# A change to a kernel

A Trainium2 kernel in raw Bass. Each change is traced through the code before it is run; then its result is given, and at the end why.

## The inputs

From the reference program:

~~~python
kernel_name = 'mk_audio_tower_d1_tok_audfeat512_r4_ddf76b'
~~~

The reference program's inputs, by name, type and shape:

~~~text
x: float32 [128, 750, 64]
L0_tok_w_off: float32 [32, 64, 16]
L0_tok_b_off: float32 [32]
L0_tok_w_def: float32 [128, 64, 16]
L0_tok_b_def: float32 [128]
L0_tok_cls_token: float32 [1, 1, 128]
L0_attn_Wq: float32 [128, 128]
L0_attn_Wk: float32 [128, 128]
L0_attn_Wv: float32 [128, 128]
L0_attn_W1: float32 [16, 256]
L0_attn_b1: float32 [16]
L0_attn_W2: float32 [1, 16]
L0_attn_b2: float32 [1]
L0_ffn_gate_w: float32 [8, 128]
L0_ffn_w1: float32 [8, 128, 128]
L0_ffn_b1: float32 [8, 128]
L0_ffn_w2: float32 [8, 128, 128]
L0_ffn_b2: float32 [8, 128]
L0_ffn_sw1: float32 [128, 128]
L0_ffn_sb1: float32 [128]
L0_ffn_sw2: float32 [128, 128]
L0_ffn_sb2: float32 [128]
~~~

## The kernel

This version passes the check below. Parts that the changes do not touch are left out, as marked.

~~~python
import concourse.bass as bass
from concourse import mybir
from contextlib import ExitStack
B, L, C = 128, 750, 64
K = 16
W = L // K
D = 128
S = W + 1
NB = 8
GB = 6
UNITS = B // NB
FULLER = (0, 4, 8, 12)
LP = 768
WP = LP // K
NG = 4
BP = NB // 2
GP = GB // 2
WG = WP // 16
NBLK = BP * WG
GBLK = GP * WG
XCOLS = 32 * NBLK
GCOLS = 32 * GBLK
TOK = GCOLS + 2 * W
COLS = NB * S
KP = K // 2
CH = LP // 128
HW = W * NG
RCOLS = 32 * WG
H = 16
E = 8
RT = 94
RN = COLS // RT
OBLK = -(-COLS // 32)
OLAST = COLS - 32 * (OBLK - 1)
QG = 6
QH = 4 * QG
EPS = 1e-5
ROUND = 8388608.0
TINY = 2.0 ** -126
CONSTS = [
# ... lines 41 to 48 left out
NFIRST = 7
AHEAD = {"m": 0, "e": 0, "r": -1, "f": -2, "g": -2, "d": -2, "c": 1, "b": 1, "n": 1, "h": 2, "k": 1, "a": 3, "p": 3,
         "q": 3, "y": 3, "t": 4, "x": 4}
SHIFTED = {
# ... lines 53 to 57 left out
ORDER = {
# ... lines 59 to 66 left out
ORDERS = {}
def wait(eng, sem, n):
    if isinstance(n, int) and n <= 0:
        return
    eng.wait_ge(sem, n)
class Chain:
    def __init__(self, eng, sem):
        self.eng, self.sem, self.n = eng, sem, 0
    def __call__(self, ins):
        ins.then_inc(self.sem, 1)
        self.n += 1
        self.eng.wait_ge(self.sem, self.n)
def audio_tower(nc, x, consts, rows, pw, pwx, est, out):
    fp32, bf16, i32 = mybir.dt.float32, mybir.dt.bfloat16, mybir.dt.int32
    ALU, ACT, AX = mybir.AluOpType, mybir.ActivationFunctionType, mybir.AxisListType
    ctx = ExitStack()
    with ctx:
        def sb(name, shape, dt=fp32):
            return ctx.enter_context(nc.sbuf_tensor(name, shape, dt))
        def sem(name):
            return ctx.enter_context(nc.semaphore(name))
        TH = sb("TH", [128, S, S])
        THf = TH[:, :, :].rearrange("p k q -> p (k q)")
        staged = {"sel": THf[0:72, 0:E * 128], "b2rep": THf[0:72, E * 128:E * 128 + 128]}
        b2r = THf[0:72, E * 128 + 128:E * 128 + 256]
        cs = {name: staged[name] if name in staged else sb("c_" + name, shape) for name, shape in CONSTS}
        ident, center = cs["ident"], cs["center"]
        wof = cs["wof"][:, :].rearrange("p (k o) -> p k o", o=32)
        wdef = cs["wdef"][:, :].rearrange("p (k d) -> p k d", d=D)
        w1e = cs["w1e"][:, :].rearrange("p (e f) -> p e f", f=128)
        w2e = cs["w2e"][:, :].rearrange("p (e f) -> p e f", f=128)
        base = cs["base"][:, :].rearrange("p (t n) -> p t n", n=4)
        identb = sb("identb", [128, 128], bf16)
        selb = sb("selb", [72, E, 128], bf16)
        b2t = [sb(f"b2t{i}", [72, 128], bf16) for i in range(3)]
        b2s = sb("b2s", [72, 128], bf16)
        spread = sb("spread", [128, 128])
        mean1 = sb("mean1", [128, 1])
        tables = sb("tables", [128, 1])
        scoreB = sb("scoreB", [128, 128])
        w1pad = sb("w1pad", [128, 2, 2, 32])
        w2blk = sb("w2blk", [128, 32])
        pe_b = sb("pe_b", [128, S])
        cls_pe = sb("cls_pe", [128, 1])
        xt = sb("xt", [128, NBLK, 4 * C])
        XT = sb("XT", [128, KP, XCOLS])
        off4 = sb("off4", [128, XCOLS])
        rowx, roww = (off4[:, 2 * RCOLS * i:2 * RCOLS * i + 2 * RCOLS].rearrange("p (e c) -> p e c", c=RCOLS) for i in range(2))
        offT = sb("offT", [128, NBLK, 32])
        px = sb("px", [128, GBLK, 4])
# ... lines 117 to 122 left out
        G = [sb(f"G{p}", [128, GBLK * 4, 2 * C]) for p in range(2)]
        VAL = sb("VAL", [128, WG * 4, C])
        VT = sb("VT", [128, KP, GCOLS + 2 * W])
        PXB = [sb(f"PXB{p}", [128, NG * WP * 8]) for p in range(2)]
        WYB = [sb(f"WYB{p}", [128, WP * 8]) for p in range(2)]
        XN = [sb(f"XN{p}", [128, 2, CH * C]) for p in range(2)]
        HT = [sb(f"HT{p}", [128, CH // 2, NG, HW]) for p in range(2)]
        h0 = [sb(f"h0{p}", [128, NB, S]) for p in range(2)]
        SQHC = sb("SQHC", [128, 2 * COLS])
        SQ = [SQHC[:, 0:COLS], sb("SQ1", [128, COLS])[:, :]]
        HC = [SQHC[:, COLS:2 * COLS], sb("HC1", [128, COLS])[:, :]]
        EST = SQHC[:, 0:2 * QG * S].rearrange("p (a n) -> p a n", a=2)
        Z = sb("Z", [128, NB, 64])
        XNE = sb("XNE", [128, 2, CH * C])
        PXE = sb("PXE", [128, NG * WP * 8])
        WYE = sb("WYE", [128, WP * 8])
        Z2 = [sb(f"Z2{p}", [128, COLS]) for p in range(2)]
        var = sb("var", [RT, RN])
        nt_ = sb("nt_", [RT, RN])
        ry = sb("ry", [RT, RN])
        ishift = sb("ishift", [RT, RN], i32)
        diag = [sb(f"diag{i}", [RT, RN, RT]) for i in range(2)]
        Y = sb("Y", [128, NB, S])
        V = sb("V", [128, NB // 2, 128])
        hq = sb("hq", [128, S])
        SC = sb("SC", [S, NB, 64])
        smx = sb("smx", [S, NB])
        ssum = sb("ssum", [S, NB])
        sinv = sb("sinv", [S, NB])
        PT = sb("PT", [128, NB // 2, 2 * S])
        h1 = [sb(f"h1{p}", [128, COLS]) for p in range(2)]
        lg = sb("lg", [RT, RN, E])
        eg = sb("eg", [RT, RN, E])
        gmx = sb("gmx", [RT, RN])
# ... lines 157 to 167 left out
        HS = sb("HS", [128, 32 * OBLK])
        HE = [sb(f"HE{i}", [128, COLS]) for i in range(4)]
        GE = [sb(f"GE{i}", [128, COLS]) for i in range(4)]
        h2 = HS
        OUTS = [sb(f"OUTS{p}", [128, OBLK, 32]) for p in range(2)]
        bank = [ctx.enter_context(nc.psum_tensor(f"bank{i}", [128, 512], fp32)) for i in range(8)]
        bank3b = bank[3][:, :].bitcast(bf16)
        awp = bank[1][:, 384:384 + GBLK * 8].rearrange("p (k s) -> p k s", s=2)
        HCB, LNB = (6, 5), (7, 5)
        def cols(t):
            return bank[t][:, 0:COLS]
        const_in, zeroed, psum_zeroed, setup_psum, setup_mats, dve_consts = (
# ... lines 180 to 185 left out
        gathered = [[sem(f"gathered{p}{j}") for j in range(GP)] for p in range(2)]
        xn_in, px_in, wy_in, out_done = ([sem(f"{n}{p}") for p in range(2)] for n in ("xn_in", "px_in", "wy_in", "out_done"))
        pw_out = sem("pw_out")
        x_turned, off_full, off_ready, ot_full, ot_read, idx_ready, pw_ready, rest_ready, e_ready = (
            sem(n) for n in ("x_turned", "off_full", "off_ready", "ot_full", "ot_read", "idx_ready", "pw_ready", "rest_ready", "e_ready"))
        nw_abs, e_abs = sem("nw_abs"), sem("e_abs")
        rowx_ready, roww_abs = sem("rowx_ready"), sem("roww_abs")
        off_first, off_first_ready, ot_first, ot_first_read, idx_first = (
            sem(n) for n in ("off_first", "off_first_ready", "ot_first", "ot_first_read", "idx_first"))
        g_free, vt_ready, tok_full, h0_ready = (sem(n) for n in ("g_free", "vt_ready", "tok_full", "h0_ready"))
        abs_ready, hat_ready, dense_full, dense_read = (
            sem(n) for n in ("abs_ready", "hat_ready", "dense_full", "dense_read"))
        hc_full, sq_ready, hc_ready, var_full, diag_ready, rstd_full, z_ready = (
            [sem(f"{n}{i}") for i in range(2)] for n in ("hc_full", "sq_ready", "hc_ready", "var_full", "diag_ready", "rstd_full", "z_ready"))
        hqk_full, y_full, y_ready, v_full, v_ready, add_ready, th_ready = (
            sem(n) for n in ("hqk_full", "y_full", "y_ready", "v_full", "v_ready", "add_ready", "th_ready"))
        s_full, sc_ready, exp_ready, p_ready, pt_full, pt_ready, av_full, h1_ready = (
            sem(n) for n in ("s_full", "sc_ready", "exp_ready", "p_ready", "pt_full",
                             "pt_ready", "av_full", "h1_ready"))
        gl_full, lg_ready, gexp_ready, c_ready, ct_full, ct_ready = (
            sem(n) for n in ("gl_full", "lg_ready", "gexp_ready", "c_ready", "ct_full", "ct_ready"))
        up_full, he_ready, cb_full, ge_ready, down_done, yacc_full, h2_ready, outs_ready = (
            sem(n) for n in ("up_full", "he_ready", "cb_full", "ge_ready", "down_done", "yacc_full", "h2_ready",
                             "outs_ready"))
        passed = sem("passed")
        dve_chain, act_chain = sem("dve_chain"), sem("act_chain")
        def load_first(eng, parts):
            for bp in parts:
                src = x[bass.ds(2 * bp, 2), :].rearrange("b (t w g n) -> g w b t n", t=WG, w=16, g=NG)
                for g in range(NG):
                    eng.dma_start(xt[32 * g:32 * g + 32, WG * bp:WG * bp + WG, :], src[g]).then_inc(x_in[bp], 16)
        def fuller_before(u):
            return sum(f < u for f in FULLER)
        def dense_before(u):
            return 2 * u + 2 * fuller_before(u)
        def later(u):
            return WG if u == 0 else 0
        def steps(engine, pieces, first, last):
            for s in range(first, last):
                for name in ORDERS.get(s, ORDER)[engine]:
                    u = s + SHIFTED[engine].get(name, AHEAD[name[0]])
                    if name in pieces and 0 <= u < UNITS:
                        pieces[name](u // 2, u % 2)
        block = ctx.enter_context(nc.Block())
        @block.sync
        def _(sp):
            def load_x(m, h):
                u = 2 * m + h
                for bp in range(BP):
                    if not (isinstance(m, int) and u == 0):
                        sp.wait_ge(x_turned, 4 * (u - 1) + bp + 1)
                    src = x[bass.ds(NB * u + 2 * bp, 2), :].rearrange(
                        "b (t w g n) -> g w b t n", t=WG, w=16, g=NG)
                    for g in range(NG):
                        sp.dma_start(xt[32 * g:32 * g + 32, WG * bp:WG * bp + WG, :], src[g]).then_inc(x_in[bp], 16)
            def next_x(m, h):
                if not (isinstance(m, int) and 2 * m + h < 1):
                    load_x(m, h)
# ... lines 244 to 258 left out
            def spread_positions(m, h):
                u = 2 * m + h
                sp.wait_ge(pw_out, 8 * 16 * (u + 1))
                sp.dma_start(PXB[h][:, :], pw[bass.ds(u, 1), 1].broadcast_to([128, NG * WP * 8])).then_inc(px_in[h], 16)
                wy = pw[bass.ds(u, 1), 0].rearrange("a (g n) -> g a n", g=NG)
                for g in range(NG):
                    sp.dma_start(WYB[h][32 * g:32 * g + 32, :], wy[g].broadcast_to([32, WP * 8])).then_inc(wy_in[h], 16)
                if u in FULLER:
                    v = fuller_before(u)
                    sp.wait_ge(pwx_out, 8 * 16 * (v + 1))
                    if v:
                        sp.wait_ge(dense_read, dense_before(FULLER[v - 1] + 1))
                    sp.dma_start(PXE[:, :], pwx[v:v + 1, 1].broadcast_to([128, NG * WP * 8])).then_inc(pxx_in, 16)
                    wy = pwx[v:v + 1, 0].rearrange("a (g n) -> g a n", g=NG)
                    for g in range(NG):
                        sp.dma_start(WYE[32 * g:32 * g + 32, :], wy[g].broadcast_to([32, WP * 8])).then_inc(wyx_in, 16)
            def load_rows(m, h):
                u = 2 * m + h
                if not (isinstance(m, int) and m == 0):
                    sp.wait_ge(dense_read, dense_before(u - 1))
                sp.dma_start(XN[h][:, :, :], x[bass.ds(NB * u + GB, 2), :].rearrange(
                    "b (p n) -> p b n", p=128)).then_inc(xn_in[h], 16)
                if u in FULLER:
                    v = fuller_before(u)
                    if v:
                        sp.wait_ge(dense_read, dense_before(FULLER[v - 1] + 1))
                    sp.dma_start(XNE[:, :, :], x[NB * u + GB - 2:NB * u + GB, :].rearrange(
                        "b (p n) -> p b n", p=128)).then_inc(xnx_in, 16)
            def write_estimate(a):
                def piece(m, h):
                    u = 2 * m + h
                    sp.wait_ge(est_ready, 2 * u + a + 1)
                    dst = est[bass.ds(u, 1), a].rearrange("u g p k -> p (u g) k")
                    sp.dma_start(dst, EST[0:128:4, a, :].rearrange("p (g k) -> p g k", k=S)).then_inc(est_out, 16)
                return piece
            def read_estimate(m, h):
                u = 2 * m + h
                src = est[bass.ds(u, 1)].rearrange("u a g (j b) k -> (u a g j) (b k)", j=4)
                sp.wait_ge(est_out, 2 * 16 * (u + 1))
                sp.dma_start(SC[:, :, 0:S], src[0:S, 0:COLS].rearrange("q (b k) -> q b k", k=S)).then_inc(est_in, 16)
            def store(m, h):
                u = 2 * m + h
                sp.wait_ge(outs_ready, u + 1)
                dst = out[bass.ds(COLS * u, 32 * (OBLK - 1)), :].rearrange("(k i) (g j) -> g i k j", i=32, g=4)
                end = out[bass.ds(COLS * u + 32 * (OBLK - 1), OLAST), :].rearrange("i (g j) -> g i j", g=4)
                for g in range(4):
                    sp.dma_start(dst[g], OUTS[h][32 * g:32 * g + 32, 0:OBLK - 1, :]).then_inc(out_done[h], 16)
                    sp.dma_start(end[g], OUTS[h][32 * g:32 * g + OLAST, OBLK - 1, :]).then_inc(out_done[h], 16)
# ... lines 307 to 314 left out
        @block.gpsimd
        def _(pool):
            for name, _s in CONSTS[1:NFIRST]:
                pool.dma_start(cs[name][:, :], consts[name]).then_inc(first_in, 16)
            pool.dma_start(ident[:, :], consts["ident"]).then_inc(ident_in, 16)
            pool.memset(w2blk[:, :], 0.0).then_inc(zeroed, 1)
            pool.memset(w1pad[:, :, :, :], 0.0).then_inc(zeroed, 1)
            pool.memset(PT[:, :, :], 0.0).then_inc(zeroed, 1)
            pool.memset(Z[:, :, :], 0.0).then_inc(zeroed, 1)
            pool.memset(SC[:, :, :], 0.0).then_inc(zeroed, 1)
            pool.memset(HS[:, :], 0.0).then_inc(zeroed, 1)
            pool.memset(VT[:, :, GCOLS - 4:GCOLS], 0.0).then_inc(zeroed, 1)
            pool.memset(spread[:, :], 0.375).then_inc(zeroed, 1)
            pool.memset(mean1[:, :], 1.0 / D).then_inc(zeroed, 1)
            def gathers(m, h):
                u = 2 * m + h
                for bp in range(GP - 1 if u in FULLER else GP):
                    if u == 0 and bp == 0:
                        pool.wait_ge(idx_first, 1)
                    else:
                        pool.wait_ge(idx_ready, u + 1)
                    if not (isinstance(m, int) and m == 0):
                        pool.wait_ge(g_free, GP * u - 5 + bp)
                    pool.sem_inc(passed, 1)
                    for k in range(4 * WG):
                        col = 4 * WG * bp + k
                        pool.indirect_dma_start(
                            out=G[h][:, col, :], out_offset=None, in_=x.rearrange("b (l c) -> (b l) c", c=C),
                            in_offset=bass.IndirectOffsetOnAxis(ap=idx[h][:, col:col + 1], axis=0),
                        ).then_inc(gathered[h][bp], 16)
# ... lines 345 to 347 left out
        def _(act):
            chain = Chain(act, act_chain)
            load_first(act, (1, 3))
            def offsets_out(m, h):
                u = 2 * m + h
                wait(act, ot_full, u)
                act.wait_ge(off_full, u + 1)
                wait(act, pw_out, 8 * 16 * u)
                wait(act, pwx_out, 8 * 16 * fuller_before(u))
                c = 32 * later(u)
                act.activation(off4[:, c:XCOLS], bank[0][:, c:XCOLS], ACT.Identity, bias=cs["boff"][:, 0:1]).then_inc(off_ready, 1)
            def first_offsets_out():
                act.wait_ge(off_first, 1)
                act.activation(off4[:, 0:32 * WG], bank[5][:, 0:32 * WG], ACT.Identity,
                               bias=cs["boff"][:, 0:1]).then_inc(off_first_ready, 1)
            def row_hats(m, h):
# ... lines 364 to 376 left out
                for i in range(2):
                    act.activation(e01[h][:, :, :, i], rest[:, :, :], ACT.Abs, bias=float(i)).then_inc(e_abs, 1)
                act.wait_ge(e_abs, 2 * u + 2)
                e = e01[h][:, :, :, :].rearrange("p t n s -> p (t n s)")
                act.activation(e, e, ACT.Relu, bias=1.0, scale=-1.0).then_inc(e_ready, 1)
            def hats(b, half):
# ... lines 383 to 397 left out
                def values(m, h):
                    u = 2 * m + h
                    if b >= 2 and u not in FULLER:
                        return
                    act.wait_ge(abs_ready, 3 * (2 * (dense_before(u) + b) + half + 1))
                    rows_ = HT[half][:, :, :, :].rearrange("p c g n -> p (c g n)")
                    act.activation(rows_, rows_, ACT.Relu, bias=1.0, scale=-1.0).then_inc(hat_ready, 1)
                return distances, values
            def squares(ln):
                def piece(m, h):
                    act.wait_ge(hc_full[ln], 2 * m + h + 1)
                    act.activation(SQ[ln], cols(HCB[ln]), ACT.Square).then_inc(sq_ready[ln], 1)
                    act.activation(HC[ln], cols(HCB[ln]), ACT.Copy).then_inc(hc_ready[ln], 1)
                return piece
            def value_rows(m, h):
                u = 2 * m + h
                act.wait_ge(v_full, u + 1)
                wait(act, av_full, u)
                act.activation(V[:, :, :], bank[7][:, :].rearrange("p (b n) -> p b n", n=128), ACT.Copy).then_inc(v_ready, 1)
            def hidden_tanh(u, half):
                act.wait_ge(add_ready, 2 * u + half + 1)
                q0, q1 = (0, QH) if half == 0 else (QH, S)
                act.activation(TH[:, q0:q1, :], TH[:, q0:q1, :], ACT.Tanh).then_inc(th_ready, 1)
            def m3(m, h):
                u = 2 * m + h
                act.wait_ge(y_full, u + 1)
                act.activation(Y[:, :, :].rearrange("p b s -> p (b s)"), cols(7), ACT.Copy).then_inc(y_ready, 1)
            def m4(m, h):
                u = 2 * m + h
                hidden_tanh(u, 0)
            def m5(m, h):
                hidden_tanh(2 * m + h, 1)
            def estimates(a):
                def piece(m, h):
                    act.wait_ge(est_full, 2 * (2 * m + h) + a + 1)
                    act.activation(EST[:, a, :], bank[7][:, 0:QG * S], ACT.Copy).then_inc(est_ready, 1)
                return piece
            def m6(m, h):
                act.wait_ge(sc_ready, 2 * m + h + 1)
                for b in range(NB):
                    ins = act.activation(SC[:, b, 0:S], SC[:, b, 0:S], ACT.Exp, bias=smx[:, b:b + 1],
                                         accum_out=ssum[:, b:b + 1])
                ins.then_inc(exp_ready, 1)
            def m7(m, h):
                act.wait_ge(pt_full, 2 * m + h + 1)
                for i in range(2):
                    ins = act.activation(PT[64 * i:64 * i + 64, :, S * i:S * i + S],
                                         bank[5][64 * i:64 * i + 64, 0:NB // 2 * S].rearrange("p (b s) -> p b s", s=S), ACT.Copy)
                ins.then_inc(pt_ready, 1)
            def m12(m, h):
                act.wait_ge(lg_ready, 2 * m + h + 1)
                act.activation(eg[:, :, :], lg[:, :, :], ACT.Exp).then_inc(gexp_ready, 1)
            def gc(m, h):
                u = 2 * m + h
                act.wait_ge(ct_full, u + 1)
                act.activation(cT[:, :], bank3b[0:72, 0:COLS], ACT.Copy).then_inc(ct_ready, 1)
            def shared_hidden(m, h):
                u = 2 * m + h
                act.wait_ge(up_full, 9 * u + 1)
                wait(act, outs_ready, u)
                act.activation(HS[:, 0:COLS], cols(2), ACT.Relu, bias=cs["fb1"][:, E:E + 1]).then_inc(he_ready, 1)
            def hidden(e):
                def piece(m, h):
                    u = 2 * m + h
                    act.wait_ge(up_full, 9 * u + e + 2)
                    wait(act, ge_ready, 8 * u + e - 3)
                    act.activation(HE[e % 4][:, :], cols(2), ACT.Relu, bias=cs["fb1"][:, e:e + 1]).then_inc(he_ready, 1)
                return piece
            act.wait_ge(zeroed, 9)
            act.activation(tables[:, :], mean1[:, :], ACT.Copy)
            act.wait_ge(psum_zeroed, 1)
            act.wait_ge(lneg_in, 16)
            pieces = {"m0": squares(0), "m3": m3, "m41": value_rows, "m4": m4, "m5": m5, "m51": estimates(0), "m52": estimates(1),
                      "r6": m6, "r7": m7, "r9": squares(1), "r12": m12,
                      "gc": gc, "fs": shared_hidden, "a3": offsets_out, "a4": row_hats}
            pieces.update({f"{'hkkk'[b]}{4 * max(b - 1, 0) + 2 * half + i}": hats(b, half)[i]
                           for b in range(4) for half in range(2) for i in range(2)})
            pieces.update({f"f{e}": hidden(e) for e in range(E)})
            first_offsets_out()
            steps("scalar", pieces, -3, -2)
            for name, _s in CONSTS[NFIRST + 1:]:
                act.dma_start(cs[name][:, :], consts[name]).then_inc(const_in, 16)
            act.wait_ge(zeroed, 1)
            for b in range(NB):
                act.dma_start(w2blk[H * b:H * b + H, 4 * b:4 * b + 1], rows["w2col"]).then_inc(blk_in, 16)
            steps("scalar", pieces, -2, 0)
            act.wait_ge(psum_zeroed, 8)
            act.wait_ge(setup_psum, 3)
            act.activation(scoreB[:, :], bank[2][:, 0:128], ACT.Copy, scale=float(D) ** -0.5).then_inc(setup_mats, 1)
            act.wait_ge(zeroed, 9)
            for qk in range(2):
                for par in range(2):
                    act.activation(w1pad[:, qk, par, H * par:H * par + H], bank[3 + qk][:, 0:H], ACT.Copy).then_inc(setup_mats, 1)
            steps("scalar", pieces, 0, UNITS + 2)
        @block.vector
        def _(dve):
# ... lines 494 to 499 left out
            def turn_x(bp):
                def piece(m, h):
                    u = 2 * m + h
                    dve.wait_ge(x_in[bp], 16 * NG * (u + 1))
                    if bp == 0:
                        wait(dve, off_full, u)
                    dve.transpose(XT[:, :, 96 * bp:96 * bp + 96].rearrange("p q (t i) -> p t q i", i=32),
                                  xt[:, WG * bp:WG * bp + WG, :].rearrange("p t (q i) -> p t q i", i=32)).then_inc(x_turned, 1)
                return piece
            def stage_a(m, h):
# ... lines 510 to 518 left out
                dve.tensor_tensor(rowx[:, first:2, :],
                                  bank[0][:, XCOLS - RCOLS * (2 - first):XCOLS].rearrange("p (e c) -> p e c", c=RCOLS),
                                  cs["rowadd"][:, :].unsqueeze(1).broadcast_to([128, 2 - first, RCOLS]),
                                  ALU.add).then_inc(rowx_ready, 1)
                places(u, a, GBLK, idx_ready, rest_ready)
                dve.wait_ge(idx_ready, u + 1)
                chain(dve.tensor_scalar(rowb[:, :], rowb[:, :], float(NB * LP), None, ALU.add))
            def places(u, a, z, placed, rested):
# ... lines 527 to 531 left out
                dve.tensor_tensor(idx[h][:, 4 * a:4 * z].rearrange("p (t n) -> p t n", n=4), rrg,
                                  rowb[:, a:z].unsqueeze(2).broadcast_to([128, z - a, 4]), ALU.add).then_inc(placed, 1)
                wait(dve, e_abs, 2 * u)
                ins = dve.scalar_tensor_tensor(rest[:, a:z, :], rrg, ROUND, pxg, ALU.subtract, ALU.subtract)
                if rested:
                    ins.then_inc(rested, 1)
                else:
                    chain(ins)
            def first_places():
                dve.wait_ge(ot_first, 1)
                dve.transpose(offT[:, 0:WG, :].rearrange("p t r -> p (t r)"), bank[5][:, 0:32 * WG]).then_inc(ot_first_read, 1)
                dve.wait_ge(ot_first_read, 1)
                places(0, 0, WG, idx_first, None)
            def rstd(ln):
                def piece(m, h):
                    dve.wait_ge(var_full[ln], 2 * m + h + 1)
                    chain(dve.tensor_scalar(var[:, :], bank[LNB[ln]][0:RT, COLS:COLS + RN], EPS, None, ALU.add))
                    chain(dve.tensor_scalar(ishift[:, :], var[:, :].bitcast(i32), 1, None, ALU.logical_shift_right))
                    chain(dve.tensor_scalar(ry[:, :].bitcast(i32), ishift[:, :], -1.0, float(0x5F1FFFF9), ALU.mult, ALU.add))
                    chain(dve.scalar_tensor_tensor(nt_[:, :], ry[:, :], -0.703952253, ry[:, :], ALU.mult, ALU.mult))
                    chain(dve.tensor_tensor(nt_[:, :], nt_[:, :], var[:, :], ALU.mult))
                    chain(dve.scalar_tensor_tensor(ry[:, :], nt_[:, :], 1.68191391, ry[:, :], ALU.add, ALU.mult))
                    chain(dve.tensor_tensor(nt_[:, :], ry[:, :], ry[:, :], ALU.mult))
                    chain(dve.tensor_tensor(nt_[:, :], nt_[:, :], var[:, :], ALU.mult))
                    chain(dve.scalar_tensor_tensor(nt_[:, :], nt_[:, :], -10.0 / 3.0, nt_[:, :], ALU.add, ALU.mult))
                    chain(dve.scalar_tensor_tensor(ry[:, :], nt_[:, :], 5.0, ry[:, :], ALU.add, ALU.mult))
                    dve.tensor_tensor(diag[ln][:, :, :], ident[0:RT, 0:RT].unsqueeze(1).broadcast_to([RT, RN, RT]),
                                      ry[:, :].unsqueeze(2).broadcast_to([RT, RN, RT]), ALU.mult).then_inc(diag_ready[ln], 1)
                return piece
            def normalize(ln):
                def piece(m, h):
                    dve.wait_ge(rstd_full[ln], 2 * m + h + 1)
                    dve.wait_ge(hc_ready[ln], 2 * m + h + 1)
                    if ln:
                        dve.tensor_tensor(Z2[h][:, :], HC[1], cols(5), ALU.mult).then_inc(z_ready[1], 1)
                    else:
                        dve.tensor_tensor(Z[:, :, 0:S], HC[0].rearrange("p (b s) -> p b s", b=NB),
                                          cols(7).rearrange("p (b s) -> p b s", b=NB), ALU.mult).then_inc(z_ready[0], 1)
                return piece
            def combine(bp):
                def piece(m, h):
                    u = 2 * m + h
                    if bp == GP - 1 and u in FULLER:
                        return
                    if bp == 0:
                        dve.wait_ge(e_ready, u + 1)
                        chain(dve.tensor_tensor(awp.rearrange("p (t n) s -> p t n s", n=4), e01[h][:, :, :, :],
                                                nw[h][:, :, :].unsqueeze(3).broadcast_to([128, GBLK, 4, 2]), ALU.mult))
                    skipped = sum(f <= u and f % 2 == h for f in FULLER) if bp == GP - 1 else 0
                    dve.wait_ge(gathered[h][bp], 16 * 4 * WG * (m + 1 - skipped))
                    k0 = 4 * WG * bp
                    n = 4 * WG
                    pairs = G[h][:, k0:k0 + n, :].rearrange("p k (s c) -> p k s c", s=2)
                    chain(dve.tensor_tensor(pairs, pairs, awp[:, k0:k0 + n, :].unsqueeze(3).broadcast_to([128, n, 2, C]), ALU.mult))
                    dve.tensor_tensor(VAL[:, :, :], pairs[:, :, 0, :], pairs[:, :, 1, :], ALU.add).then_inc(g_free, 1)
                    dve.wait_ge(g_free, GP * u + bp + 1)
                    if bp == 0:
                        wait(dve, tok_full, u)
                    dve.transpose(VT[:, :, 96 * bp:96 * bp + 96].rearrange("p q (t i) -> p t q i", i=32),
                                  VAL[:, :, :].rearrange("p (t n) (c i) -> p t (n c) i", t=WG, i=32)).then_inc(vt_ready, 1)
                return piece
            def dense_out(b):
                def piece(m, h):
                    u = 2 * m + h
                    if b >= 2 and u not in FULLER:
                        return
                    dve.wait_ge(dense_full, 2 * (dense_before(u) + b + 1))
                    got = bank[0][:, 0:2 * HW].rearrange("p (c n w) -> p c n w", c=2, n=4)
                    if b < 2:
                        dve.wait_ge(wy_in[h], 16 * NG * (m + 1))
                        dst = VT[:, :, GCOLS + W * b:GCOLS + W * b + W].rearrange("p (n c) w -> p c n w", c=2)
                        src = WYB[h][:, :]
                    else:
                        dve.wait_ge(wyx_in, 16 * NG * (fuller_before(u) + 1))
                        dst = VT[:, :, GCOLS - 96:GCOLS].rearrange("p (n c) (w i) -> p c n i w", c=2, i=2)[:, :, :, b - 2, 0:W]
                        src = WYE[:, :]
                    wait(dve, tok_full, u)
                    wy = src.rearrange("p (n w i) -> p i n w", n=4, i=2)[:, b % 2, :, 0:W]
                    for c in range(2):
                        ins = dve.tensor_tensor(dst[:, c], got[:, c], wy, ALU.mult)
                    ins.then_inc(dense_read, 1)
                    if b == 3:
                        dve.wait_ge(dense_read, dense_before(u + 1))
                        dve.sem_inc(g_free, 1)
                        dve.sem_inc(vt_ready, 1)
                return piece
            def b3(m, h):
                dve.wait_ge(tok_full, 2 * m + h + 1)
                got = bank[0][:, 0:GCOLS].rearrange("p (a w i) -> p a i w", a=GP, i=2)
                dst = h0[h][:, 0:GB, 1:S].rearrange("p (a i) w -> p a i w", i=2)
                for a in range(GP):
                    dve.tensor_tensor(dst[:, a], got[:, a, :, 0:W], pe_b[:, 1:S].unsqueeze(1).broadcast_to([128, 2, W]), ALU.add)
                dve.tensor_tensor(h0[h][:, GB:NB, 1:S], bank[0][:, GCOLS:TOK].rearrange("p (b w) -> p b w", b=2),
                                  pe_b[:, 1:S].unsqueeze(1).broadcast_to([128, 2, W]), ALU.add).then_inc(h0_ready, 1)
            def m3(m, h):
                dve.wait_ge(hqk_full, 2 * m + h + 1)
                chain(dve.tensor_scalar(hq[:, :], bank[6][:, 0:S], cs["b1h"][:, 0:1], None, ALU.add))
                pair_sums(0)
            def pair_sums(half):
                q0, q1 = (0, QH) if half == 0 else (QH, S)
                dve.tensor_tensor(TH[:, q0:q1, :], hq[:, q0:q1].unsqueeze(2).broadcast_to([128, q1 - q0, S]),
                                  bank[6][:, S:2 * S].unsqueeze(1).broadcast_to([128, q1 - q0, S]), ALU.add).then_inc(add_ready, 1)
            def m4(m, h):
                pair_sums(1)
            def m6(m, h):
                dve.wait_ge(s_full, 2 * m + h + 1)
                sc = bank[6][0:S, 0:COLS].rearrange("p (b s) -> p b s", b=NB)
                dve.wait_ge(est_in, 16 * (2 * m + h + 1))
                chain(dve.scalar_tensor_tensor(SC[:, :, 0:S], sc, cs["b2col"][0:S, 0:1], SC[:, :, 0:S], ALU.add, ALU.add))
                dve.tensor_reduce(smx[:, :], SC[:, :, 0:S], AX.X, ALU.max, negate=True).then_inc(sc_ready, 1)
            def m7(m, h):
                dve.wait_ge(exp_ready, 2 * m + h + 1)
                chain(dve.reciprocal(sinv[:, :], ssum[:, :]))
                dve.tensor_tensor(SC[:, :, 0:S], SC[:, :, 0:S], sinv[:, :].unsqueeze(2).broadcast_to([S, NB, S]),
                                  ALU.mult).then_inc(p_ready, 1)
            def m8(m, h):
                dve.wait_ge(av_full, 2 * m + h + 1)
                dve.tensor_tensor(h1[h][:, :], cols(5), h0[h][:, :, :].rearrange("p b s -> p (b s)"), ALU.add).then_inc(h1_ready, 1)
            def m12(m, h):
                u = 2 * m + h
                dve.wait_ge(gl_full, u + 1)
                glv = bank[5][0:RT, 0:RN * E].rearrange("p (t e) -> p t e", e=E)
                chain(dve.reduce_max(gmx[:, :], glv, AX.X))
                dve.tensor_tensor(lg[:, :, :], glv, gmx[:, :].unsqueeze(2).broadcast_to([RT, RN, E]),
                                  ALU.subtract).then_inc(lg_ready, 1)
            def m13(m, h):
                other = lg[:, :, :].unsqueeze(2).broadcast_to([RT, RN, E, E])
                own = lg[:, :, :].unsqueeze(3).broadcast_to([RT, RN, E, E])
                dve.wait_ge(lg_ready, 2 * m + h + 1)
                chain(dve.tensor_tensor(gt[:, :, :, :], other, own, ALU.subtract))
                gtv = gt[:, :, :, :].rearrange("p t i j -> p t (i j)")
                chain(dve.tensor_tensor(gtv, gtv, least[:, :].unsqueeze(1).broadcast_to([RT, RN, E * E]), ALU.is_ge))
                chain(dve.reduce_sum(rank[:, :, :], gt[:, :, :, :], AX.X))
# ... lines 665 to 673 left out
                def thrice(t):
                    return t[:, :, :].unsqueeze(2).broadcast_to([RT, RN, 3, E])
# ... lines 676 to 679 left out
            def weighted(e):
                def piece(m, h):
                    u = 2 * m + h
                    dve.wait_ge(he_ready, 9 * u + e + 2)
                    dve.wait_ge(cb_full, 8 * u + e + 1)
                    wait(dve, down_done, 9 * u + e - (2 if e >= 4 else 3))
                    dve.tensor_tensor(GE[e % 4][:, :], HE[e % 4][:, :], cols(3), ALU.mult).then_inc(ge_ready, 1)
                return piece
            def d8(m, h):
                dve.wait_ge(yacc_full, 2 * m + h + 1)
                dve.scalar_tensor_tensor(h2[:, 0:COLS], cols(4), cs["sb2"][:, 0:1], h1[h][:, :], ALU.add, ALU.add).then_inc(h2_ready, 1)
            def d9(m, h):
                u = 2 * m + h
                dve.wait_ge(h2_ready, u + 1)
                if not (isinstance(m, int) and m == 0):
                    dve.wait_ge(out_done[h], 8 * 16 * m)
                dve.transpose(OUTS[h][:, :, :].rearrange("p k j -> p (k j)"), h2[:, :]).then_inc(outs_ready, 1)
# ... lines 697 to 732 left out
        def _(pe):
            def b3(m, h):
                u = 2 * m + h
                if u == 0:
                    pe.wait_ge(const_in, 16 * (len(CONSTS) - NFIRST - 1))
                pe.wait_ge(vt_ready, GP * (u + 1))
                pe.wait_ge(dense_read, dense_before(u + 1))
                for q in range(KP):
                    mm = pe.matmul(bank[0][:, 0:TOK], wdef[:, q, :], VT[:, q, :], start=(q == 0), stop=(q == KP - 1))
                mm.then_inc(tok_full, 1)
            def a3(m, h):
                u = 2 * m + h
                if isinstance(m, int) and u < 2:
                    wait(pe, rowx_ready, u)
                else:
                    pe.wait_ge(h0_ready, u - 1)
                pe.wait_ge(x_turned, 4 * (u + 1))
                offsets(bank[0], 32 * later(u), XCOLS).then_inc(off_full, 1)
            def offsets(psum, c, z):
                for r in range(2):
                    for g in range(4):
                        q = 4 * r + g
                        mm = pe.matmul(psum[32 * g:32 * g + 32, c:z], wof[:, q, :], XT[:, q, c:z],
                                       start=(r == 0), stop=(r == 1), skip_group_check=True)
                return mm
            def a4(m, h):
                u = 2 * m + h
                c = 32 * later(u)
                pe.wait_ge(off_ready, u + 1)
                pe.matmul(bank[0][:, c:XCOLS], cs["selm"][:, :], off4[:, c:XCOLS], start=True, stop=True).then_inc(ot_full, 1)
            def first_places():
                pe.wait_ge(x_turned, 1)
                offsets(bank[5], 0, 32 * WG).then_inc(off_first, 1)
                pe.wait_ge(off_first_ready, 1)
                pe.matmul(bank[5][:, 0:32 * WG], cs["selm"][:, :], off4[:, 0:32 * WG], start=True, stop=True).then_inc(ot_first, 1)
            def dense(b, half):
                def piece(m, h):
                    u = 2 * m + h
                    if b >= 2 and u not in FULLER:
                        return
                    rows_, bb = (XN[h], b) if b < 2 else (XNE, b - 2)
                    if half == 0:
                        if b:
                            pe.wait_ge(dense_read, dense_before(u) + b)
                        elif u >= UNITS - 1:
                            pe.wait_ge(h0_ready, u)
                        else:
                            pe.wait_ge(rowx_ready, u + 2)
                        if b < 2:
                            pe.wait_ge(xn_in[h], 16 * (m + 1))
                        else:
                            pe.wait_ge(xnx_in, 16 * (fuller_before(u) + 1))
                    pe.wait_ge(hat_ready, 2 * (dense_before(u) + b) + half + 1)
                    for c in range(2):
                        for k in range(CH // 2):
                            ch = CH // 2 * half + k
                            for g in range(NG):
                                mm = pe.matmul(bank[0][32 * g:32 * g + 32, HW * c:HW * c + HW],
                                               rows_[:, bb, C * ch + 32 * c:C * ch + 32 * c + 32], HT[half][:, k, g, :],
                                               start=(c == 0 and ch == 0), stop=(ch == CH - 1), skip_group_check=True)
                    mm.then_inc(dense_full, 1)
                return piece
            def centered(ln):
                def piece(m, h):
                    u = 2 * m + h
                    if ln:
                        pe.wait_ge(h1_ready, u + 1)
                        src = h1[h][:, :]
                    else:
                        wait(pe, sc_ready, u)
                        pe.wait_ge(h0_ready, u + 1)
                        src = h0[h][:, :, :].rearrange("p b s -> p (b s)")
                    pe.matmul(cols(HCB[ln]), center[:, :], src, start=True, stop=True).then_inc(hc_full[ln], 1)
                return piece
            def variance(ln):
                def piece(m, h):
                    u = 2 * m + h
                    if ln:
                        pe.wait_ge(hc_ready[1], u + 1)
                    else:
                        wait(pe, est_ready, 2 * u)
                    pe.wait_ge(sq_ready[ln], u + 1)
                    for t in range(RN):
                        mm = pe.matmul(bank[LNB[ln]][0:RT, COLS + t:COLS + t + 1], SQ[ln][:, RT * t:RT * t + RT], mean1[:, :],
                                       start=True, stop=True)
                    mm.then_inc(var_full[ln], 1)
                return piece
            def spread_rstd(ln):
                def piece(m, h):
                    pe.wait_ge(diag_ready[ln], 2 * m + h + 1)
                    pe.matmul(cols(LNB[ln]), spread[0:RT, :], diag[ln][:, :, :].rearrange("p t r -> p (t r)"),
                              start=True, stop=True).then_inc(rstd_full[ln], 1)
                return piece
            def values(m, h):
                pe.wait_ge(y_ready, 2 * m + h + 1)
                for b in range(NB // 2):
                    mm = pe.matmul(bank[7][:, 128 * b:128 * b + 128], Z[:, 2 * b:2 * b + 2, :].rearrange("p b s -> p (b s)"),
                                   cs["wvT"][:, :], start=True, stop=True)
                mm.then_inc(v_full, 1)
            def m3(m, h):
                u = 2 * m + h
                pe.wait_ge(z_ready[0], u + 1)
                for qk in range(2):
                    for par in range(2):
                        for g in range(4):
                            mm = pe.matmul(bank[6][32 * g:32 * g + 32, qk * S:qk * S + S], w1pad[:, qk, par, :],
                                           Z[:, 2 * g + par, 0:S], start=(par == 0), stop=(par == 1), skip_group_check=True)
                mm.then_inc(hqk_full, 1)
                pe.matmul(cols(7), scoreB[:, :], Z[:, :, 0:S], start=True, stop=True).then_inc(y_full, 1)
            def m5(m, h):
                u = 2 * m + h
                pe.wait_ge(add_ready, 2 * u + 2)
                for b in range(NB):
                    mm = pe.matmul(bank[6][0:S, S * b:S * b + S], Y[:, b, :], Z[:, b, 0:S], start=True, stop=True)
                mm.then_inc(s_full, 1)
            def estimate(a):
                def piece(m, h):
                    u = 2 * m + h
                    pe.wait_ge(th_ready, 2 * u + a + 1)
                    if a == 0:
                        pe.wait_ge(v_ready, u + 1)
                    else:
                        pe.wait_ge(est_ready, 2 * u + 1)
                    for j in range(4):
                        q0, q1 = QH * a + j, min(QH * a + QH, S)
                        n = len(range(q0, q1, 4))
                        mm = pe.matmul(bank[7][32 * j:32 * j + 32, 0:n * S], w2blk[:, :], TH[:, q0:q1:4, :],
                                       start=True, stop=True, skip_group_check=True)
                    mm.then_inc(est_full, 1)
                return piece
            def m7(m, h):
                pe.wait_ge(p_ready, 2 * m + h + 1)
                wait(pe, lg_ready, 2 * m + h)
                pe.sem_inc(passed, 1)
                for b in range(NB // 2):
                    mm = pe.transpose(bank[5][:, S * b:S * b + S], SC[:, 2 * b:2 * b + 2, :].rearrange("p b s -> p (b s)"),
                                      ident[0:S, 0:S])
                mm.then_inc(pt_full, 1)
            def m8(m, h):
                pe.wait_ge(pt_ready, 2 * m + h + 1)
                for b in range(NB // 2):
                    mm = pe.matmul(bank[5][:, 2 * S * b:2 * S * b + 2 * S], V[:, b, :], PT[:, b, :], start=True, stop=True)
                mm.then_inc(av_full, 1)
            def m12(m, h):
                u = 2 * m + h
                pe.wait_ge(z_ready[1], u + 1)
                for t in range(RN):
                    mm = pe.matmul(bank[5][0:RT, E * t:E * t + E], Z2[h][:, RT * t:RT * t + RT], cs["gwT"][:, :],
                                   start=True, stop=True)
                mm.then_inc(gl_full, 1)
            def gc(m, h):
                u = 2 * m + h
                pe.wait_ge(c_ready, u + 1)
                wait(pe, ge_ready, 8 * u)
                for t in range(RN):
                    mm = pe.transpose(bank3b[0:72, RT * t:RT * t + RT], c3[:, t, :, :, :].rearrange("p a b e -> p (a b e)"),
                                      identb[0:RT, 0:RT])
                mm.then_inc(ct_full, 1)
            def up(e):
                def piece(m, h):
                    u = 2 * m + h
                    if e == E:
                        wait(pe, he_ready, 9 * u)
                    else:
                        pe.wait_ge(he_ready, 9 * u + e + 1)
                    pe.matmul(cols(2), w1e[:, e, :], Z2[h][:, :], start=True, stop=True).then_inc(up_full, 1)
                return piece
            def spread_weights(e):
                def piece(m, h):
                    u = 2 * m + h
                    if e == 0:
                        pe.wait_ge(ct_ready, u + 1)
                    else:
                        pe.wait_ge(ge_ready, 8 * u + e)
                    pe.matmul(cols(3), selb[:, e, :], cT[:, :], start=True, stop=True).then_inc(cb_full, 1)
                return piece
            def down(e):
                def piece(m, h):
                    u = 2 * m + h
                    if e == E:
                        pe.wait_ge(he_ready, 9 * u + 1)
                        wait(pe, h2_ready, u)
                    else:
                        pe.wait_ge(ge_ready, 8 * u + e + 1)
                    pe.matmul(cols(4), w2e[:, e, :], HS[:, 0:COLS] if e == E else GE[e % 4][:, :],
                              start=(e == E), stop=False).then_inc(down_done, 1)
                return piece
            def d8(m, h):
                pe.matmul(cols(4), b2s[:, :], cT[:, :], start=False, stop=True).then_inc(yacc_full, 1)
# ... lines 922 to 945 left out
def kernel(**inputs):
# ... lines 947 to 952 left out
    def taps(w):
        o = w.shape[0]
        return w.reshape(o, 2, 32, NG, 4).transpose(3, 2, 4, 1, 0).reshape(128, KP * o)
# ... lines 956 to 981 left out
    host = {
        "ident": np.eye(128, dtype=f), "wof": taps(a["L0_tok_w_off"][dydx]), "selm": selm.reshape(128, 128),
# ... lines 984 to 987 left out
        "w1qT": W1[:, :D].T, "w1kT": W1[:, D:].T, "b1h": np.tile(a["L0_attn_b1"], NB)[:, None],
# ... lines 989 to 992 left out
        "b2col": np.broadcast_to(a["L0_attn_b2"], (128, 1)), "b2rep": np.tile(a["L0_ffn_b2"], (9, 1)),
        "b2mask": np.repeat(np.tile(np.eye(3, dtype=f), (3, 1)), E, 0), "sb2": a["L0_ffn_sb2"][:, None],
# ... lines 995 to 998 left out
    for name, v in host.items():
        v = np.ascontiguousarray(v)
        arrays[f"in_{name}"] = v
        aps[name] = nc.dram_tensor(f"in_{name}", v.shape, mybir.dt.from_np(v.dtype), kind="ExternalInput").ap()
    out = nc.dram_tensor("out_0", (B * S, D), mybir.dt.float32, kind="ExternalOutput").ap()
    pw = nc.dram_tensor("pw", (UNITS, 2, NG * WP * 8), mybir.dt.float32, kind="Internal").ap()
    est = nc.dram_tensor("est", (UNITS, 2, QG, 32, S), mybir.dt.float32, kind="Internal").ap()
    pwx = nc.dram_tensor("pwx", (len(FULLER), 2, NG * WP * 8), mybir.dt.float32, kind="Internal").ap()
# ... lines 1007 to 1010 left out
~~~

## The check

Each version is built for the chip and then run in the instruction-level simulator with its race detector on. The run must end, and the outputs must be finite and agree with the reference within bounds. A version can fail by a data race, a semaphore race, a deadlock, NaN or inf, wrong values, a read of memory that it has not written, or a refusal by the build. The simulator fills memory that was never written with NaN and refuses most reads of bytes that still belong to an earlier tile. The race detector takes semaphore waits and drains, with what follows from them, as order. Queue order serves between TensorE's matmuls and transposes, except in the row-tile case below; on another engine it does not order a compute instruction's write after an earlier compute instruction's read, whatever the distance. It also counts as data races, when nothing orders them, two engines on one PSUM bank and 32-partition quadrant, reads included; two matmuls from different row tiles of one tiling mode into one bank and quadrant; and two Pool instructions in which different Q7 cores both read or both write the same 16 partitions, the cores being counted from each operand's start partition. A wait on an engine's compute instruction covers its earlier compute instructions. Most reads of SBUF or PSUM bytes last written under another tensor's name are refused, padding included.

## Change 1, to the kernel above

~~~diff
--- before.py
+++ after.py
@@ -101,7 +101,7 @@
         b2t = [sb(f"b2t{i}", [72, 128], bf16) for i in range(3)]
         b2s = sb("b2s", [72, 128], bf16)
         spread = sb("spread", [128, 128])
-        mean1 = sb("mean1", [128, 1])
+        mean1 = sb("mean1", [128, 32])
         tables = sb("tables", [128, 1])
         scoreB = sb("scoreB", [128, 128])
         w1pad = sb("w1pad", [128, 2, 2, 32])
@@ -137,11 +137,11 @@
         PXE = sb("PXE", [128, NG * WP * 8])
         WYE = sb("WYE", [128, WP * 8])
         Z2 = [sb(f"Z2{p}", [128, COLS]) for p in range(2)]
-        var = sb("var", [RT, RN])
-        nt_ = sb("nt_", [RT, RN])
-        ry = sb("ry", [RT, RN])
-        ishift = sb("ishift", [RT, RN], i32)
-        diag = [sb(f"diag{i}", [RT, RN, RT]) for i in range(2)]
+        var = sb("var", [128, RT])
+        nt_ = sb("nt_", [128, RT])
+        ry = sb("ry", [128, RT])
+        ishift = sb("ishift", [128, RT], i32)
+        rstdT = [sb(f"rstdT{i}", [128, RT]) for i in range(2)]
         Y = sb("Y", [128, NB, S])
         V = sb("V", [128, NB // 2, 128])
         hq = sb("hq", [128, S])
@@ -195,8 +195,8 @@
         g_free, vt_ready, tok_full, h0_ready = (sem(n) for n in ("g_free", "vt_ready", "tok_full", "h0_ready"))
         abs_ready, hat_ready, dense_full, dense_read = (
             sem(n) for n in ("abs_ready", "hat_ready", "dense_full", "dense_read"))
-        hc_full, sq_ready, hc_ready, var_full, diag_ready, rstd_full, z_ready = (
-            [sem(f"{n}{i}") for i in range(2)] for n in ("hc_full", "sq_ready", "hc_ready", "var_full", "diag_ready", "rstd_full", "z_ready"))
+        hc_full, sq_ready, hc_ready, var_full, rstd_ready, rstd_full, z_ready = (
+            [sem(f"{n}{i}") for i in range(2)] for n in ("hc_full", "sq_ready", "hc_ready", "var_full", "rstd_ready", "rstd_full", "z_ready"))
         hqk_full, y_full, y_ready, v_full, v_ready, add_ready, th_ready = (
             sem(n) for n in ("hqk_full", "y_full", "y_ready", "v_full", "v_ready", "add_ready", "th_ready"))
         s_full, sc_ready, exp_ready, p_ready, pt_full, pt_ready, av_full, h1_ready = (
@@ -324,7 +324,7 @@
             pool.memset(SC[:, :, :], 0.0).then_inc(zeroed, 1)
             pool.memset(HS[:, :], 0.0).then_inc(zeroed, 1)
             pool.memset(VT[:, :, GCOLS - 4:GCOLS], 0.0).then_inc(zeroed, 1)
-            pool.memset(spread[:, :], 0.375).then_inc(zeroed, 1)
+            pool.memset(spread[:, :], 0.375 / 32).then_inc(zeroed, 1)
             pool.memset(mean1[:, :], 1.0 / D).then_inc(zeroed, 1)
             def gathers(m, h):
                 u = 2 * m + h
@@ -464,7 +464,7 @@
                     act.activation(HE[e % 4][:, :], cols(2), ACT.Relu, bias=cs["fb1"][:, e:e + 1]).then_inc(he_ready, 1)
                 return piece
             act.wait_ge(zeroed, 9)
-            act.activation(tables[:, :], mean1[:, :], ACT.Copy)
+            act.activation(tables[:, :], mean1[:, 0:1], ACT.Copy)
             act.wait_ge(psum_zeroed, 1)
             act.wait_ge(lneg_in, 16)
             pieces = {"m0": squares(0), "m3": m3, "m41": value_rows, "m4": m4, "m5": m5, "m51": estimates(0), "m52": estimates(1),
@@ -545,7 +545,7 @@
             def rstd(ln):
                 def piece(m, h):
                     dve.wait_ge(var_full[ln], 2 * m + h + 1)
-                    chain(dve.tensor_scalar(var[:, :], bank[LNB[ln]][0:RT, COLS:COLS + RN], EPS, None, ALU.add))
+                    chain(dve.tensor_scalar(var[:, :], bank[LNB[ln]][:, COLS:COLS + RT], EPS, None, ALU.add))
                     chain(dve.tensor_scalar(ishift[:, :], var[:, :].bitcast(i32), 1, None, ALU.logical_shift_right))
                     chain(dve.tensor_scalar(ry[:, :].bitcast(i32), ishift[:, :], -1.0, float(0x5F1FFFF9), ALU.mult, ALU.add))
                     chain(dve.scalar_tensor_tensor(nt_[:, :], ry[:, :], -0.703952253, ry[:, :], ALU.mult, ALU.mult))
@@ -554,9 +554,7 @@
                     chain(dve.tensor_tensor(nt_[:, :], ry[:, :], ry[:, :], ALU.mult))
                     chain(dve.tensor_tensor(nt_[:, :], nt_[:, :], var[:, :], ALU.mult))
                     chain(dve.scalar_tensor_tensor(nt_[:, :], nt_[:, :], -10.0 / 3.0, nt_[:, :], ALU.add, ALU.mult))
-                    chain(dve.scalar_tensor_tensor(ry[:, :], nt_[:, :], 5.0, ry[:, :], ALU.add, ALU.mult))
-                    dve.tensor_tensor(diag[ln][:, :, :], ident[0:RT, 0:RT].unsqueeze(1).broadcast_to([RT, RN, RT]),
-                                      ry[:, :].unsqueeze(2).broadcast_to([RT, RN, RT]), ALU.mult).then_inc(diag_ready[ln], 1)
+                    dve.scalar_tensor_tensor(rstdT[ln][:, :], nt_[:, :], 5.0, ry[:, :], ALU.add, ALU.mult).then_inc(rstd_ready[ln], 1)
                 return piece
             def normalize(ln):
                 def piece(m, h):
@@ -812,16 +810,19 @@
                     else:
                         wait(pe, est_ready, 2 * u)
                     pe.wait_ge(sq_ready[ln], u + 1)
-                    for t in range(RN):
-                        mm = pe.matmul(bank[LNB[ln]][0:RT, COLS + t:COLS + t + 1], SQ[ln][:, RT * t:RT * t + RT], mean1[:, :],
-                                       start=True, stop=True)
+                    for j in range(RN):
+                        mm = pe.matmul(bank[LNB[ln]][32 * j:32 * j + 32, COLS:COLS + RT], mean1[:, :], SQ[ln][:, RT * j:RT * j + RT],
+                                       start=True, stop=True, skip_group_check=True)
                     mm.then_inc(var_full[ln], 1)
                 return piece
             def spread_rstd(ln):
                 def piece(m, h):
-                    pe.wait_ge(diag_ready[ln], 2 * m + h + 1)
-                    pe.matmul(cols(LNB[ln]), spread[0:RT, :], diag[ln][:, :, :].rearrange("p t r -> p (t r)"),
-                              start=True, stop=True).then_inc(rstd_full[ln], 1)
+                    pe.wait_ge(rstd_ready[ln], 2 * m + h + 1)
+                    for j in range(RN):
+                        mm = pe.matmul(bank[LNB[ln]][:, RT * j:RT * j + RT], spread[32 * j:32 * j + 32, :],
+                                       rstdT[ln][32 * j:32 * j + 32, :],
+                                       start=True, stop=True, skip_group_check=True)
+                    mm.then_inc(rstd_full[ln], 1)
                 return piece
             def values(m, h):
                 pe.wait_ge(y_ready, 2 * m + h + 1)
~~~

### Trace

1. The diff, hunk by hunk.
- `mean1` grows from [128, 1] to [128, 32].
- `var`, `nt_`, `ry`, `ishift` become [128, RT]; `diag` goes and two `rstdT` [128, RT] come.
- The semaphore pair `diag_ready` is renamed `rstd_ready`.
- The Pool memset of `spread` writes 0.375 / 32.
- The ScalarE warm-up reads `mean1[:, 0:1]`.
- `rstd` reads `bank[LNB[ln]][:, COLS:COLS + RT]`; its last op writes `rstdT[ln]` and increments `rstd_ready[ln]`.
- `variance` issues RN matmuls into partitions 32j to 32j+31 of banks 7 and 5.
- `spread_rstd` issues RN matmuls from partitions 32j to 32j+31 of `spread` and `rstdT` into all partitions of bank 7 or 5.

2. Constants. L = 750 and K = 16 give W = 46, S = 47. COLS = 8 * 47 = 376, RT = 94, RN = 4. `LNB = (7, 5)`. COLS + RT = 470, within the 512 fp32 of one bank.

3. Space. `diag` took 2 * 4 * 94 * 4 = 3008 bytes per partition. The four small tiles grow from 16 to 376 bytes each (1440 more), the two `rstdT` take 752, and `mean1` takes 124 more. The total is 2316, below 3008, so SBUF use shrinks.

4. Setup operands. `pool.memset(mean1[:, :], 1.0 / D)` covers all 32 columns and the `spread` memset all 128 rows. They are among nine `zeroed` increments. ScalarE waits for `zeroed` at 9 before its later pieces, and PE reaches `variance(0)` only through `sq_ready[0]`, raised by ScalarE's `squares(0)`. That piece runs from `steps`, after `act.wait_ge(zeroed, 9)`. Both operands are therefore written and ordered before PE reads them.

5. `variance`. Could the new matmuls from one row position collide? Stationary `mean1[:, :]` has K = 128 and M = 32; moving `SQ[ln][:, RT * j:RT * j + RT]` has 94 columns. For j = 0, 1, 2, 3 the outputs are partitions 0:32, 32:64, 64:96, 96:128 at columns 376:470. All contract over the full 128 rows, so they differ in column tile only and each has its own quadrant. The Trainium skill's tensor engine page gives the start partition of the output as the column tile, and 32j is legal. Each `start=True` clears bits in its own quadrant only, and nothing accumulates across them. All four quadrants are written before `var_full[ln]`, because matmuls complete in order. This closes.

6. Live data at columns 376:470. In bank 7, `values` writes 0:512 and `value_rows` reads it. `variance(0)` waits for `est_ready` at 2u, which follows the previous unit's `v_ready` through `estimate(0)`. In bank 5, `variance(1)` waits for `hc_ready[1]`, downstream of `h1_ready`, where DVE has read the attention result. No unread value is overwritten in what is printed.

7. `rstd` on DVE. The first read takes 128 partitions of 94 columns, all written by step 5. The ops are of one shape, [128, 94], and every SBUF operand starts at partition 0. All but the last are chained. The last reads `nt_` and `ry`, both already waited on, and writes `rstdT[ln]`. Does the next `rstd` overwrite `ry` while the last op still reads it? Its first op writes `var` and is chained; the wait covers earlier DVE instructions, so `ry` is free before its rewrite. The WAR on `rstdT[ln]` against PE's reads closes by the next `var_full[ln]`, a later PE instruction than the previous `spread_rstd`.

8. Arithmetic. Partition 32j + r holds the variance of column 94j + c for every r in 0..31, since `mean1`'s columns are equal. Summing 32 equal `rstdT` rows times 0.375 / 32 gives 0.375 * `rstdT`, which is rstd. The factor is exact in binary. Output columns 94j:94j+94 match the order of `SQ`. The values are those intended.

9. `spread_rstd`, for ln = 0 at unit 0. PE waits `rstd_ready[0]` at 1, then issues:
- j = 0: rows 0:32, output `bank[7][:, 0:94]`;
- j = 1: rows 32:64, output `bank[7][:, 94:188]`;
- j = 2: rows 64:96, output `bank[7][:, 188:282]`;
- j = 3: rows 96:128, output `bank[7][:, 282:376]`.
K = 32 at start partitions 0, 32, 64 and 96 puts each in its own row tile, with M = 128 covering all four quadrants. Is anything placed between them? The loop body is only the `pe.matmul`; the sole increment is `mm.then_inc(rstd_full[ln], 1)` after the loop. There is no wait between j = 0 and j = 1.

10. Do disjoint columns rescue this? The Trainium skill's PSUM page says that different row tiles may not access one bank at the same time, and that two TensorE writes from different row tiles of one tiling mode into one bank and quadrant raise a collision. The rule goes by bank and quadrant, not by address. Its tensor engine page shows such row tiles starting about 4 ns apart, so they overlap; 94 columns of streaming is much longer. The check's race rule names exactly this pair, and queue order is stated not to serve across such row tiles.

11. Does the old form differ? It used one matmul, `spread[0:RT, :]`, with one row position, so no such pair existed. The other printed multi-matmul groups into one bank (`offsets`, `dense`, `estimate`, `m3`, `m8` among them) read operands starting at partition 0. The hazard is therefore new.

12. Remaining places. Readers after `rstd_full` are ordered: `normalize` waits on it, and in-order completion covers all four matmuls. The added cross-row-tile transitions back to K = 128 matmuls are of another tiling mode. Stationary and moving operands share their start partition 32j, so the build has no visible reason to refuse.

13. Weighing. Layout, values, space and semaphore counts hold. Four unsynchronised matmuls from four row tiles write bank 7, and later bank 5, in the same quadrants. The fault occurs on every schedule, first at unit 0's layer norm, before any output is compared. The forecast is a data race by PSUM bank conflict between TensorE writes.

Verdict before the run: it fails with a data race (chance of passing: 4 in 100).

### Result

The version failed with a data race.

~~~text
PsumBankConflict: PSUM bank conflict (core 0): PE WRITE(bank7) and the earlier PE WRITE(bank7) both use PSUM bank 7, partitions 0-31, and nothing orders them: the earlier instruction is PE instruction #293 and engine PE is only synchronized with PE instructions through #268. PSUM collision: two Tensor Engine matmuls from different row tiles (stationary operands at SBUF partitions 0 and 32, tiling mode 32x128) write the same PSUM bank quadrant (partitions 0-127 and 0-127) without ordering. The PE array runs different row tiles of one tiling mode concurrently; on trn2 this is NRT error 1004 (PSUM_COLLISION) at 4 or more fp32 columns per matmul and silently wrong sums at 1-2 columns.
Prior Instruction I-8061 :  PE Matmult wait:S[rstd_ready0]>=1 out=[dt.float32@bank7_set:[[512, 128], [1, 94]]] in=[dt.float32@rstdT0_set:[[94, 32], [1, 94]], dt.float32@spread_set:[[128, 32], [1, 128]]] start_tensor_calc=True stop_tensor_calc=True tile_size=(32, 128) tile_position=(0, 0) 
Current Instruction I-8062 :  PE Matmult out=[dt.float32@bank7_set+94:[[512, 128], [1, 94]]] in=[dt.float32@rstdT0_set+3008:[[94, 32], [1, 94]], dt.float32@spread_set+4096:[[128, 32], [1, 128]]] start_tensor_calc=True stop_tensor_calc=True tile_size=(32, 128) tile_position=(32, 0) 
~~~

## Trying a fix

Steps 9 and 10 found this fault. PE's write I-8061 reads `rstdT0_set` and `spread_set` from partition 0, and I-8062 reads them from partition 32. Both are 32x128 tiles writing `bank7`, with no wait between them. A repair must wait between the four row tiles.

~~~diff
--- before.py
+++ after.py
@@ -559,5 +559,5 @@
             def normalize(ln):
                 def piece(m, h):
-                    dve.wait_ge(rstd_full[ln], 2 * m + h + 1)
+                    dve.wait_ge(rstd_full[ln], RN * (2 * m + h + 1))
                     dve.wait_ge(hc_ready[ln], 2 * m + h + 1)
                     if ln:
@@ -820,8 +820,9 @@
                     pe.wait_ge(rstd_ready[ln], 2 * m + h + 1)
                     for j in range(RN):
-                        mm = pe.matmul(bank[LNB[ln]][:, RT * j:RT * j + RT], spread[32 * j:32 * j + 32, :],
-                                       rstdT[ln][32 * j:32 * j + 32, :],
-                                       start=True, stop=True, skip_group_check=True)
-                    mm.then_inc(rstd_full[ln], 1)
+                        if j:
+                            pe.wait_ge(rstd_full[ln], RN * (2 * m + h) + j)
+                        pe.matmul(bank[LNB[ln]][:, RT * j:RT * j + RT], spread[32 * j:32 * j + 32, :],
+                                  rstdT[ln][32 * j:32 * j + 32, :],
+                                  start=True, stop=True, skip_group_check=True).then_inc(rstd_full[ln], 1)
                 return piece
             def values(m, h):
~~~

Each matmul after the first waits for the previous one, in bank 7 and bank 5 alike. `rstd_full` rises by RN per unit, so `normalize` waits for RN * (u + 1), and PE's own waits ask only for increments already issued, so they cannot deadlock. No space is added. The risk is a left-out wait on `rstd_full`, or a later fault in the wider `variance` output, whose printed readers look ordered. Chance of passing: 88 in 100.

The patched version passed the check.

The run confirms that a wait before each later row tile, with `normalize` counting RN per unit, passes the check; the patched version was not run on a chip. The patch cures the fault and keeps the change's layout, but gives up the overlap of the four matmuls. "A repair must wait" is too strong: matmuls that all take 128 rows would share one row position and need no wait between them.

## Why change 1 failed

The deciding rule stands in the message and on the Trainium skill's PSUM page: different row tiles of one tiling mode may not write one bank and quadrant unordered, disjoint columns or not. The page measured error 1004 at four or more fp32 columns, so a chip would be harmed too; each matmul here has 94. Before the change, one matmul per layer norm took all its rows from partition 0, so no second row tile existed.

The trace in hindsight. Steps 9 and 10 decided it, and both hold. The patched version leaves the `variance` matmuls, the 128-row `rstd` ops and the `rstd_ready` semaphores as they are, so its run supports steps 5 to 8 in the simulator. It also keeps the four row tiles and the move back to K = 128 matmuls, and that move raised no fault. No deciding step rested on left-out lines.

To carry over. When a matmul is split into several that take operands from different 32-partition starts, check whether their outputs share a PSUM bank and quadrant. Disjoint columns and TensorE queue order do not separate row tiles of one tiling mode there.
